# A change to a kernel

A Trainium2 kernel in raw Bass. Each change is traced through the code before it is run; then its result is given, and at the end why.

## The kernel

This version passes the check below.

~~~python
from contextlib import ExitStack
import numpy as np
import concourse.bass as bass
from concourse import mybir
F32 = mybir.dt.float32
F32R = mybir.dt.float32r
I32 = mybir.dt.int32
ALU = mybir.AluOpType
ACT = mybir.ActivationFunctionType
P = 128
BATCH = 512
BT = BATCH // P
FIELDS = 40
DIM = 64
DENSE = 16
PAIRS = FIELDS * (FIELDS - 1) // 2
KP = FIELDS // 2
SP_ = KP // 2
H1, H2 = 512, 256
BLOCKS = 4
PER_CHUNK = 16
X_RING = 4
LOOKED_UP = 2
CODE_RING = 4
G_RING = 4
W_RING = 4
RAW_RING = 4
P_RING = 3
DVE_SPLITS = 50
LAG = 1
STEPS = 3
LOOK = 3
def pair(i, j):
    return i * FIELDS - i * (i + 1) // 2 + j - i - 1
def plan_groups():
    groups = []
    for k in reversed(range(KP)):
        for M in range(k // 2 + 1, SP_):
            groups.append((k, [(i, (pair(i, 2 * m), pair(i, 2 * m + 1)), m)
                               for m in (2 * M, 2 * M + 1) for i in (2 * k, 2 * k + 1)]))
        if k % 2 == 0:
            own = [(2 * c, (None, pair(2 * c, 2 * c + 1)), c) for c in (k, k + 1)]
            cross = [(i, (pair(i, 2 * k + 2), pair(i, 2 * k + 3)), k + 1) for i in (2 * k, 2 * k + 1)]
            groups.append((k, own + cross))
    return groups
GROUPS = plan_groups()
NG = len(GROUPS)
NU = NG // 2
CHUNKS = -(-NG // PER_CHUNK)
LAST_ROWS = 2 * (NG - PER_CHUNK * (CHUNKS - 1))
DENSE_AT = 32 * (BLOCKS - 1) + LAST_ROWS
AHEAD = 5
PARAMS_AT = 12
def arrival(k):
    return KP - 1 - k
def first_group(u):
    return next((n for n, (k, _) in enumerate(GROUPS) if arrival(k) >= u), NG)
def last_use(u):
    return first_group(u + 1 if u % 2 else u + 2) - 1
def order():
    u = 0
    for n in range(NG):
        while u < KP and first_group(u) - AHEAD <= n:
            yield "fields", u
            u += 1
        yield "group", n
def table_split(rows):
    used = max(d for d in range(1, P + 1) if rows % d == 0)
    return used, rows // used
def tower_kernel(nc, w_units, ids, ids_by_field, tables, dense, w1, b1, w2, b2, w3, out):
    with ExitStack() as ctx:
        def sb(name, shape, dt=F32):
            return ctx.enter_context(nc.sbuf_tensor(name, shape, dt))
        def ps(name, shape, dt=F32):
            return ctx.enter_context(nc.psum_tensor(name, shape, dt))
        def sem(name):
            return ctx.enter_context(nc.semaphore(name))
        ids_sb = sb("ids_sb", [P, FIELDS * BT], I32)
        ident = sb("ident", [P, P])
        looked_up = [2 * (KP - 1 - u) + f for u in range(LOOKED_UP) for f in range(2)]
        splits = {f: table_split(tables[f].shape[0]) for f in looked_up}
        small = {f: sb(f"small_{f}", [splits[f][0], splits[f][1], DIM]) for f in looked_up}
        ids_wide = sb("ids_wide", [P, len(looked_up), BATCH], I32)
        first_row = sb("first_row", [P, len(looked_up)], I32)
        first_row_f = sb("first_row_f", [P, len(looked_up)])
        codes = sb("codes", [P, CODE_RING, BATCH])
        halves = sb("halves", [P, 2 * (2 * PER_CHUNK - 1)])
        rows = sb("rows", [P, G_RING, BT, 2 * DIM])
        E = sb("E", [P, KP, BATCH])
        parts = sb("parts", [P, 2, 2, BATCH], F32R)
        x = sb("x", [P, X_RING, 2, 2, BATCH], F32R)
        w_raw = sb("w_raw", [P, RAW_RING, 2 * BLOCKS // 2 * P])
        w_high = sb("w_high", [P, 2, 2 * BLOCKS // 2 * P], F32R)
        w_low = sb("w_low", [P, 2, 2 * BLOCKS // 2 * P], F32R)
        w_hl = sb("w_hl", [P, W_RING, 2, 2 * BLOCKS // 2 * P], F32R)
        prod = sb("prod", [P, P_RING, BLOCKS, BATCH])
        z = sb("z", [P, CHUNKS, BATCH])
        w1_sb = sb("w1_sb", [P, CHUNKS, H1])
        w2_sb = sb("w2_sb", [P, H1 // P, H2])
        w3_sb = sb("w3_sb", [P, H2 // P])
        b1_sb = sb("b1_sb", [P, H1 // P])
        b2_sb = sb("b2_sb", [P, H2 // P])
        y_sb = sb("y_sb", [1, BATCH])
        h1 = E[:, 0:H1 // P, :]
        h2 = E[:, H1 // P:H1 // P + H2 // P, :]
        ps_t = ps("ps_t", [P, STEPS, 2, BATCH])
        ps_e = ps("ps_e", [P, BATCH])
        ps_z = ps("ps_z", [P, BATCH])
        free = [(2 * NG + s) % STEPS for s in range(STEPS)]
        h1_bank = [ps_e[:], ps_t[:, free[0], 0, :], ps_t[:, free[0], 1, :], ps_t[:, free[1], 0, :]]
        h2_bank = [ps_t[:, free[1], 1, :], ps_t[:, free[2], 0, :]]
        y_bank = ps_t[:, free[2], 1, :]
        e_bank = [ps_e[:], ps_t[:, STEPS - 1, 0, :], ps_t[:, STEPS - 1, 1, :]] + [ps_e[:]] * (KP - 3)
        ids_loaded = sem("ids_loaded")
        params_loaded = sem("params_loaded")
        wide_loaded = sem("wide_loaded")
        small_loaded = {f: sem(f"small_loaded{f}") for f in looked_up}
        first_row_ready = sem("first_row_ready")
        first_row_cast = sem("first_row_cast")
        code_ready = sem("code_ready")
        code_used = sem("code_used")
        ident_zeroed = sem("ident_zeroed")
        ident_ready = sem("ident_ready")
        halves_zeroed = sem("halves_zeroed")
        halves_ready = sem("halves_ready")
        rows_loaded = [sem(f"rows_loaded{i}") for i in range(G_RING)]
        transposed = sem("transposed")
        e_copied = sem("e_copied")
        high_ready = sem("high_ready")
        low_ready = sem("low_ready")
        x_loaded = [sem(f"x_loaded{i}") for i in range(X_RING)]
        raw_loaded = [sem(f"raw_loaded{i}") for i in range(RAW_RING)]
        w_high_ready = sem("w_high_ready")
        w_high_placed = sem("w_high_placed")
        w_low_dve = sem("w_low_dve")
        w_low_pool = sem("w_low_pool")
        w_low_placed = [sem(f"w_low_placed{i}") for i in range(W_RING)]
        step_done = sem("step_done")
        product_ready = sem("product_ready")
        group_reduced = sem("group_reduced")
        z_copied = sem("z_copied")
        z_tail_copied = sem("z_tail_copied")
        h1_summed = sem("h1_summed")
        h1_ready = sem("h1_ready")
        h2_summed = sem("h2_summed")
        h2_ready = sem("h2_ready")
        y_summed = sem("y_summed")
        y_ready = sem("y_ready")
        stored = sem("stored")
        code_list = [[(f, c) for c in range(max(splits[f][1] for f in looked_up[2 * u:2 * u + 2]))
                      for f in looked_up[2 * u:2 * u + 2] if c < splits[f][1]] for u in range(LOOKED_UP)]
        def wait_low(eng, m):
            if m < DVE_SPLITS:
                eng.wait_ge(w_low_dve, m + 1)
            else:
                eng.wait_ge(w_low_pool, m + 1 - DVE_SPLITS)
        def wait_rows(eng, u):
            g = u - LOOKED_UP
            eng.wait_ge(rows_loaded[g % G_RING], 16 * 2 * BT * (g // G_RING + 1))
        def low_weights(eng, m):
            eng.wait_ge(w_high_ready, m + 1)
            if m >= 2:
                eng.wait_ge(w_low_placed[(m - 2) % W_RING], 32 * ((m - 2) // W_RING + 1))
            eng.tensor_tensor(w_low[:, m % 2, :], w_raw[:, m % RAW_RING, :], w_high[:, m % 2, :],
                              ALU.subtract).then_inc(w_low_dve if m < DVE_SPLITS else w_low_pool, 1)
        block = ctx.enter_context(nc.Block())
        @block.sync
        def _(sp):
            sp.dma_start(ids_sb[:], ids).then_inc(ids_loaded, 16)
            low = min(looked_up)
            sp.dma_start(ids_wide[:], ids_by_field[None, low:low + len(looked_up), :].to_broadcast(
                [P, len(looked_up), BATCH])).then_inc(wide_loaded, 16)
            for f in looked_up:
                sp.dma_start(small[f][:], tables[f].rearrange("(p c) n -> p c n", p=splits[f][0])).then_inc(
                    small_loaded[f], 16)
            def load_params():
                for c in range(CHUNKS):
                    sp.dma_start(w1_sb[:, c, :], w1[c]).then_inc(params_loaded, 16)
                sp.dma_start(z[DENSE_AT:DENSE_AT + DENSE, CHUNKS - 1, :], dense).then_inc(params_loaded, 16)
                sp.dma_start(w2_sb[:], w2).then_inc(params_loaded, 16)
                sp.dma_start(w3_sb[:], w3).then_inc(params_loaded, 16)
                sp.dma_start(b1_sb[:], b1).then_inc(params_loaded, 16)
                sp.dma_start(b2_sb[:], b2).then_inc(params_loaded, 16)
            def load_weights(m):
                if m >= RAW_RING:
                    wait_low(sp, m - RAW_RING)
                    sp.wait_ge(w_high_placed, 2 * (m - RAW_RING) + 2)
                sp.dma_start(w_raw[:, m % RAW_RING, :], w_units[m]).then_inc(raw_loaded[m % RAW_RING], 16)
            def place_low(m):
                wait_low(sp, m)
                if m >= W_RING:
                    sp.wait_ge(step_done, 4 * (m - W_RING) + 4)
                for odd, (src, dst) in enumerate(((0, DIM), (DIM, 0))):
                    sp.dma_start(w_hl[dst:dst + DIM, m % W_RING, odd, :].bitcast(F32),
                                 w_low[src:src + DIM, m % 2, :].bitcast(F32)).then_inc(
                                     w_low_placed[m % W_RING], 16)
            def spread_parts(u):
                if u >= X_RING:
                    sp.wait_ge(step_done, 2 * last_use(u - X_RING) + 2)
                sp.wait_ge(high_ready, u + 1)
                sp.wait_ge(low_ready, u + 1)
                for f in range(2):
                    for half in (0, DIM):
                        sp.dma_start(x[half:half + DIM, u % X_RING, f, :, :].bitcast(F32),
                                     parts[f * DIM:(f + 1) * DIM, u % 2, :, :].bitcast(F32)).then_inc(
                                         x_loaded[u % X_RING], 16)
            for m in range(RAW_RING):
                load_weights(m)
            for m in range(LOOK):
                place_low(m)
                load_weights(m + RAW_RING)
            for kind, at in order():
                if kind == "fields":
                    spread_parts(at)
                    if at == PARAMS_AT:
                        load_params()
                elif at % 2 == 0 and at // 2 + LOOK < NU:
                    place_low(at // 2 + LOOK)
                    if at // 2 + LOOK + RAW_RING < NU:
                        load_weights(at // 2 + LOOK + RAW_RING)
            sp.wait_ge(y_ready, 1)
            sp.dma_start(out, y_sb[:]).then_inc(stored, 16)
            sp.wait_ge(stored, 16)
        @block.gpsimd
        def _(pool):
            pool.memset(ident[:], 0.0).then_inc(ident_zeroed, 1)
            pool.wait_ge(ident_zeroed, 1)
            pool.affine_select(out=ident[:], in_=ident[:], compare_op=ALU.not_equal, fill=1.0, base=0,
                               pattern=[[-1, P]], channel_multiplier=1).then_inc(ident_ready, 1)
            for i, f in enumerate(looked_up):
                pool.iota(first_row[:, i:i + 1], pattern=[[0, 1]], base=0,
                          channel_multiplier=splits[f][1]).then_inc(first_row_ready, 1)
            pool.wait_ge(ids_loaded, 16)
            def gather(u):
                k = KP - 1 - u
                g = u - LOOKED_UP
                if g >= G_RING:
                    pool.wait_ge(transposed, g - G_RING + 1)
                for f in range(2):
                    for b in range(BT):
                        col = (2 * k + f) * BT + b
                        pool.indirect_dma_start(
                            rows[:, g % G_RING, b, f * DIM:(f + 1) * DIM], None, tables[2 * k + f],
                            bass.IndirectOffsetOnAxis(ap=ids_sb[:, col:col + 1], axis=0),
                        ).then_inc(rows_loaded[g % G_RING], 16)
            for u in range(LOOKED_UP, KP):
                gather(u)
        @block.scalar
        def _(act):
            def high_weights(m):
                act.wait_ge(raw_loaded[m % RAW_RING], 16 * (m // RAW_RING + 1))
                if m >= 2:
                    wait_low(act, m - 2)
                act.activation(w_high[:, m % 2, :], w_raw[:, m % RAW_RING, :], ACT.Copy).then_inc(w_high_ready, 1)
                if m >= W_RING:
                    act.wait_ge(step_done, 4 * (m - W_RING) + 4)
                for odd, at in enumerate((0, DIM)):
                    act.activation(w_hl[at:at + DIM, m % W_RING, odd, :], w_raw[at:at + DIM, m % RAW_RING, :],
                                   ACT.Copy).then_inc(w_high_placed, 1)
            def split_fields(u):
                if u < LOOKED_UP:
                    act.wait_ge(code_used, sum(len(codes_of) for codes_of in code_list[:u + 1]))
                else:
                    act.wait_ge(transposed, u - LOOKED_UP + 1)
                act.activation(E[:, KP - 1 - u, :], e_bank[u], ACT.Copy).then_inc(e_copied, 1)
                if u >= 2:
                    act.wait_ge(x_loaded[(u - 2) % X_RING], 64 * ((u - 2) // X_RING + 1))
                act.activation(parts[:, u % 2, 0, :], e_bank[u], ACT.Copy).then_inc(high_ready, 1)
            def copy_z(c):
                if c < CHUNKS - 1:
                    act.wait_ge(group_reduced, PER_CHUNK * (c + 1))
                    act.activation(z[:, c, :], ps_z[:], ACT.Copy).then_inc(z_copied, 1)
                else:
                    act.wait_ge(group_reduced, NG)
                    top = 32 * (BLOCKS - 1)
                    act.activation(z[0:top, c, :], ps_z[0:top, :], ACT.Copy).then_inc(z_copied, 1)
            for m in range(LOOK):
                high_weights(m)
            for kind, at in order():
                if kind == "fields":
                    split_fields(at)
                elif kind == "group":
                    if at % 2 == 0 and at // 2 + LOOK < NU:
                        high_weights(at // 2 + LOOK)
                    if at >= LAG and (at - LAG) % PER_CHUNK == PER_CHUNK - 1:
                        copy_z((at - LAG) // PER_CHUNK)
            copy_z(CHUNKS - 1)
            act.wait_ge(params_loaded, 16 * (CHUNKS + 5))
            for m in range(H1 // P):
                act.wait_ge(h1_summed, m + 1)
                act.activation(h1[:, m, :], h1_bank[m], ACT.Relu, bias=b1_sb[:, m:m + 1]).then_inc(h1_ready, 1)
            for m in range(H2 // P):
                act.wait_ge(h2_summed, m + 1)
                act.activation(h2[:, m, :], h2_bank[m], ACT.Relu, bias=b2_sb[:, m:m + 1]).then_inc(h2_ready, 1)
            act.wait_ge(y_summed, 1)
            act.activation(y_sb[:], y_bank[0:1, :], ACT.Copy).then_inc(y_ready, 1)
        @block.vector
        def _(dve):
            dve.memset(halves[:], 0.0).then_inc(halves_zeroed, 1)
            mid = 2 * (PER_CHUNK - 1)
            dve.wait_ge(halves_zeroed, 1)
            dve.memset(halves[0:DIM, mid:mid + 1], 1.0).then_inc(halves_ready, 1)
            dve.memset(halves[DIM:P, mid + 1:mid + 2], 1.0).then_inc(halves_ready, 1)
            low = min(looked_up)
            dve.wait_ge(first_row_ready, len(looked_up))
            dve.tensor_copy(first_row_f[:], first_row[:]).then_inc(first_row_cast, 1)
            dve.wait_ge(first_row_cast, 1)
            dve.wait_ge(wide_loaded, 16)
            def low_fields(u):
                dve.wait_ge(high_ready, u + 1)
                dve.tensor_tensor(parts[:, u % 2, 1, :], e_bank[u], parts[:, u % 2, 0, :],
                                  ALU.subtract).then_inc(low_ready, 1)
            weights_split = 0
            def encode(u):
                nonlocal weights_split
                before = sum(len(codes_of) for codes_of in code_list[:u])
                for j, (f, c) in enumerate(code_list[u], start=before):
                    if u == 1 and j - before == CODE_RING + 2:
                        low_fields(0)
                    if u == 0 and j - before >= CODE_RING + 2 and j % 2 == 0 and weights_split < LOOK:
                        low_weights(dve, weights_split)
                        weights_split += 1
                    if j >= CODE_RING:
                        dve.wait_ge(code_used, j - CODE_RING + 1)
                    used, i = splits[f][0], looked_up.index(f)
                    dve.tensor_scalar(codes[0:used, j % CODE_RING, :], ids_wide[0:used, f - low, :], float(c),
                                      first_row_f[0:used, i:i + 1], ALU.subtract, ALU.is_equal).then_inc(
                                          code_ready, 1)
            def multiply(n):
                slot = n % P_RING
                if n >= P_RING:
                    dve.wait_ge(group_reduced, n - P_RING + 1)
                blocks = GROUPS[n][1]
                for s in range(2):
                    m0, m1 = blocks[2 * s][2], blocks[2 * s + 1][2]
                    dve.wait_ge(e_copied, arrival(min(m0, m1)) + 1)
                    dve.wait_ge(step_done, 2 * n + s + 1)
                    if m0 == m1:
                        multiplier = E[:, m0, None, :].to_broadcast([P, 2, BATCH])
                    else:
                        multiplier = E[:, m0:m0 + 2, :]
                    dve.tensor_tensor(prod[:, slot, 2 * s:2 * s + 2, :], ps_t[:, (2 * n + s) % STEPS, :, :], multiplier,
                                      ALU.mult).then_inc(product_ready, 1)
            for u in range(LOOKED_UP):
                encode(u)
            for kind, at in order():
                if kind == "fields":
                    if at:
                        low_fields(at)
                else:
                    if at % 2 == 0 and at // 2 + LOOK < min(NU, DVE_SPLITS):
                        low_weights(dve, at // 2 + LOOK)
                    multiply(at)
            dve.wait_ge(group_reduced, NG)
            top = 32 * (BLOCKS - 1)
            dve.tensor_copy(z[top:top + LAST_ROWS, CHUNKS - 1, :],
                            ps_z[top:top + LAST_ROWS, :]).then_inc(z_tail_copied, 1)
        @block.tensor
        def _(pe):
            def look_up_fields(u):
                before = sum(len(codes_of) for codes_of in code_list[:u])
                for j, (f, c) in enumerate(code_list[u], start=before):
                    if c == 0:
                        pe.wait_ge(small_loaded[f], 16)
                    pe.wait_ge(code_ready, j + 1)
                    half = f % 2 * DIM
                    last = pe.matmul(e_bank[u][half:half + DIM, :], small[f][:, c, :],
                                     codes[0:splits[f][0], j % CODE_RING, :],
                                     start=(c == 0), stop=(c == splits[f][1] - 1)).then_inc(code_used, 1)
            def transpose_fields(u):
                wait_rows(pe, u)
                if u >= 3:
                    pe.wait_ge(low_ready, u if u > 3 else 1)
                for b in range(BT):
                    last = pe.transpose(e_bank[u][:, b * P:(b + 1) * P], rows[:, (u - LOOKED_UP) % G_RING, b, :],
                                        ident[:])
                last.then_inc(transposed, 1)
            def products(n):
                m = n // 2
                pe.wait_ge(w_high_placed, 2 * m + 2)
                pe.wait_ge(w_low_placed[m % W_RING], 32 * (m // W_RING + 1))
                k, blocks = GROUPS[n]
                for s in range(2):
                    step = 2 * n + s
                    if step >= STEPS:
                        pe.wait_ge(product_ready, step - STEPS + 1)
                    for j in range(2):
                        b = 2 * s + j
                        i = blocks[b][0]
                        u = arrival(i // 2)
                        pe.wait_ge(x_loaded[u % X_RING], 64 * (u // X_RING + 1))
                        col = (n % 2 * 2 + b // 2) * P
                        for part in range(2):
                            last = pe.matmul(ps_t[:, step % STEPS, j, :], w_hl[:, m % W_RING, b % 2, col:col + P],
                                             x[:, u % X_RING, i % 2, part, :],
                                             start=(part == 0), stop=(part == 1))
                    last.then_inc(step_done, 1)
            def reduce(n):
                pe.wait_ge(product_ready, 2 * n + 2)
                c, q = divmod(n, PER_CHUNK)
                if c >= 1 and q == 0:
                    pe.wait_ge(z_copied, c)
                at = 2 * (PER_CHUNK - 1 - q)
                for b in range(BLOCKS):
                    last = pe.matmul(ps_z[32 * b:32 * b + 32, :], halves[:, at:at + 32],
                                     prod[:, n % P_RING, b, :], start=(q == 0),
                                     stop=(q == PER_CHUNK - 1 or n == NG - 1))
                last.then_inc(group_reduced, 1)
            pe.wait_ge(ident_ready, 1)
            pe.wait_ge(halves_ready, 2)
            for kind, at in order():
                if kind == "fields":
                    look_up_fields(at) if at < LOOKED_UP else transpose_fields(at)
                else:
                    products(at)
                    if at >= LAG:
                        reduce(at - LAG)
            for n in range(NG - LAG, NG - 1):
                reduce(n)
            pe.wait_ge(params_loaded, 16 * (CHUNKS + 5))
            pe.wait_ge(z_copied, CHUNKS - 1)
            pe.wait_ge(low_ready, KP)
            def sum_h1(m, c0, c1):
                for c in range(c0, c1):
                    used = DENSE_AT + DENSE if c == CHUNKS - 1 else P
                    last = pe.matmul(h1_bank[m], w1_sb[0:used, c, m * P:(m + 1) * P], z[0:used, c, :],
                                     start=(c == 0), stop=(c == CHUNKS - 1))
                return last
            for m in range(3):
                sum_h1(m, 0, CHUNKS - 1)
            reduce(NG - 1)
            for m in range(3, H1 // P):
                sum_h1(m, 0, CHUNKS - 1)
            pe.wait_ge(z_copied, CHUNKS)
            pe.wait_ge(z_tail_copied, 1)
            for m in range(H1 // P):
                sum_h1(m, CHUNKS - 1, CHUNKS).then_inc(h1_summed, 1)
            for c in range(H1 // P):
                pe.wait_ge(h1_ready, c + 1)
                for m in range(H2 // P):
                    last = pe.matmul(h2_bank[m], w2_sb[:, c, m * P:(m + 1) * P], h1[:, c, :],
                                     start=(c == 0), stop=(c == H1 // P - 1))
                    if c == H1 // P - 1:
                        last.then_inc(h2_summed, 1)
            for c in range(H2 // P):
                pe.wait_ge(h2_ready, c + 1)
                last = pe.matmul(y_bank[0:1, :], w3_sb[:, c:c + 1], h2[:, c, :],
                                 start=(c == 0), stop=(c == H2 // P - 1))
            last.then_inc(y_summed, 1)
def z_rows():
    at = np.full((CHUNKS, P), -1)
    for n, (_, blocks) in enumerate(GROUPS):
        for b, (_, halves, _) in enumerate(blocks):
            for h, p in enumerate(halves):
                if p is not None:
                    at[n // PER_CHUNK, 32 * b + 2 * (n % PER_CHUNK) + h] = p
    at[CHUNKS - 1, DENSE_AT:DENSE_AT + DENSE] = PAIRS + np.arange(DENSE)
    return at
def kernel(**inputs):
    from concourse import bacc
    from concourse.bass_utils import run_bass_kernel_spmd
    a = {k: np.asarray(v) for k, v in inputs.items()}
    f32 = a["L0_rec_W"].dtype
    w = np.concatenate([a["L0_rec_W"], np.zeros((1, DIM, DIM), f32)])
    rows = [[[PAIRS if p is None else p for p in halves] for _, halves, _ in blocks] for _, blocks in GROUPS]
    w_units = w[np.array(rows).reshape(NU, 2, 2, 2, 2)].transpose(0, 3, 5, 1, 2, 4, 6)
    w1 = np.concatenate([a["W_top1"], np.zeros((1, H1), f32)])[z_rows()]
    arrays = {
        "w_units": w_units.reshape(NU, P, 2 * BLOCKS // 2 * P),
        "ids_t": a["ids"].reshape(BT, P, FIELDS).transpose(1, 2, 0).reshape(P, FIELDS * BT),
        "ids_by_field": a["ids"].T,
        "dense_t": a["dense_ctx"].T,
        "w1": w1,
        "b1": a["b_top1"].reshape(H1 // P, P).T,
        "w2": a["W_top2"].reshape(H1 // P, P, H2).transpose(1, 0, 2),
        "b2": a["b_top2"].reshape(H2 // P, P).T,
        "w3": a["W_top3"].reshape(H2 // P, P).T,
    }
    for f in range(FIELDS):
        arrays[f"tbl_{f}"] = a[f"tbl_{f}"]
    arrays = {f"in_{k}": np.ascontiguousarray(v) for k, v in arrays.items()}
    nc = bacc.Bacc("TRN2", target_bir_lowering=False, num_devices=1)
    ap = {k: nc.dram_tensor(k, v.shape, mybir.dt.from_np(v.dtype), kind="ExternalInput").ap()
          for k, v in arrays.items()}
    out = nc.dram_tensor("out_y", (1, BATCH), F32, kind="ExternalOutput").ap()
    tower_kernel(nc, ap["in_w_units"], ap["in_ids_t"], ap["in_ids_by_field"], [ap[f"in_tbl_{f}"] for f in range(FIELDS)],
                 ap["in_dense_t"], ap["in_w1"], ap["in_b1"], ap["in_w2"], ap["in_b2"], ap["in_w3"], out)
    r = run_bass_kernel_spmd(nc, [arrays], core_ids=[0])
    return r.results[0]["out_y"].reshape(BATCH, 1)
~~~

## The check

Each version is built for the chip and then run in the instruction-level simulator with its race detector on. The run must end, and the outputs must be finite and agree with the reference within bounds. A version can fail by a data race, a semaphore race, a deadlock, NaN or inf, wrong values, a read of memory that it has not written, or a refusal by the build. The simulator fills memory that was never written with NaN and refuses most reads of bytes that still belong to an earlier tile. The race detector takes semaphore waits and drains, with what follows from them, as order. Queue order serves between TensorE's matmuls and transposes, except in the row-tile case below; on another engine it does not order a compute instruction's write after an earlier compute instruction's read, whatever the distance. It also counts as data races, when nothing orders them, two engines on one PSUM bank and 32-partition quadrant, reads included; two matmuls from different row tiles of one tiling mode into one bank and quadrant; and two Pool instructions in which different Q7 cores both read or both write the same 16 partitions, the cores being counted from each operand's start partition. A wait on an engine's compute instruction covers its earlier compute instructions. Most reads of SBUF or PSUM bytes last written under another tensor's name are refused, padding included.

## Change 1, to the kernel above

~~~diff
--- before.py
+++ after.py
@@ -19,14 +19,16 @@
 H1, H2 = 512, 256
 BLOCKS = 4
 PER_CHUNK = 16
+PARTS_RING = 4
+FIRST = 4
 X_RING = 4
 LOOKED_UP = 2
-CODE_RING = 4
+CODE_RING = 7
 G_RING = 4
 W_RING = 4
 RAW_RING = 4
-P_RING = 3
-DVE_SPLITS = 50
+P_RING = 4
+DVE_SPLITS = 33
 LAG = 1
 STEPS = 3
 LOOK = 3
@@ -49,18 +51,22 @@
 CHUNKS = -(-NG // PER_CHUNK)
 LAST_ROWS = 2 * (NG - PER_CHUNK * (CHUNKS - 1))
 DENSE_AT = 32 * (BLOCKS - 1) + LAST_ROWS
+LATE = 2
+EARLY_AHEAD = (5, 5, 5, 5, 4, 4, 4, 4, 4, 4)
 AHEAD = 5
 PARAMS_AT = 12
 def arrival(k):
     return KP - 1 - k
 def first_group(u):
     return next((n for n, (k, _) in enumerate(GROUPS) if arrival(k) >= u), NG)
+def new_turns(n):
+    return [u for u in range(KP) if first_group(u) == n]
 def last_use(u):
     return first_group(u + 1 if u % 2 else u + 2) - 1
-def order():
+def order(late=0):
     u = 0
     for n in range(NG):
-        while u < KP and first_group(u) - AHEAD <= n:
+        while u < KP and first_group(u) - (AHEAD - late if u >= len(EARLY_AHEAD) else EARLY_AHEAD[u]) <= n:
             yield "fields", u
             u += 1
         yield "group", n
@@ -79,21 +85,29 @@
         ident = sb("ident", [P, P])
         looked_up = [2 * (KP - 1 - u) + f for u in range(LOOKED_UP) for f in range(2)]
         splits = {f: table_split(tables[f].shape[0]) for f in looked_up}
-        small = {f: sb(f"small_{f}", [splits[f][0], splits[f][1], DIM]) for f in looked_up}
-        ids_wide = sb("ids_wide", [P, len(looked_up), BATCH], I32)
         first_row = sb("first_row", [P, len(looked_up)], I32)
         first_row_f = sb("first_row_f", [P, len(looked_up)])
-        codes = sb("codes", [P, CODE_RING, BATCH])
         halves = sb("halves", [P, 2 * (2 * PER_CHUNK - 1)])
         rows = sb("rows", [P, G_RING, BT, 2 * DIM])
         E = sb("E", [P, KP, BATCH])
-        parts = sb("parts", [P, 2, 2, BATCH], F32R)
+        parts = sb("parts", [P, PARTS_RING, 2, BATCH], F32R)
         x = sb("x", [P, X_RING, 2, 2, BATCH], F32R)
-        w_raw = sb("w_raw", [P, RAW_RING, 2 * BLOCKS // 2 * P])
-        w_high = sb("w_high", [P, 2, 2 * BLOCKS // 2 * P], F32R)
-        w_low = sb("w_low", [P, 2, 2 * BLOCKS // 2 * P], F32R)
-        w_hl = sb("w_hl", [P, W_RING, 2, 2 * BLOCKS // 2 * P], F32R)
+        w_raw = sb("w_raw", [P, RAW_RING, BLOCKS * P])
+        w_high = sb("w_high", [P, 2, BLOCKS * P], F32R)
+        w_low = sb("w_low", [P, 2, BLOCKS * P], F32R)
+        w_hl = sb("w_hl", [P, W_RING, 2, BLOCKS * P], F32R)
         prod = sb("prod", [P, P_RING, BLOCKS, BATCH])
+        scratch = prod[:].rearrange("p a b n -> p (a b n)")
+        small, at = {}, 0
+        for f in looked_up:
+            used, c = splits[f]
+            small[f] = scratch[0:used, at:at + c * DIM].rearrange("p (c n) -> p c n", c=c)
+            at += c * DIM
+        ids_wide = scratch[:, at:at + len(looked_up) * BATCH].bitcast(I32).rearrange(
+            "p (f n) -> p f n", f=len(looked_up))
+        at += len(looked_up) * BATCH
+        codes = scratch[:, at:at + CODE_RING * BATCH].rearrange(
+            "p (c n) -> p c n", c=CODE_RING)
         z = sb("z", [P, CHUNKS, BATCH])
         w1_sb = sb("w1_sb", [P, CHUNKS, H1])
         w2_sb = sb("w2_sb", [P, H1 // P, H2])
@@ -113,7 +127,7 @@
         e_bank = [ps_e[:], ps_t[:, STEPS - 1, 0, :], ps_t[:, STEPS - 1, 1, :]] + [ps_e[:]] * (KP - 3)
         ids_loaded = sem("ids_loaded")
         params_loaded = sem("params_loaded")
-        wide_loaded = sem("wide_loaded")
+        wide_loaded = [sem(f"wide_loaded{u}") for u in range(LOOKED_UP)]
         small_loaded = {f: sem(f"small_loaded{f}") for f in looked_up}
         first_row_ready = sem("first_row_ready")
         first_row_cast = sem("first_row_cast")
@@ -167,12 +181,12 @@
         @block.sync
         def _(sp):
             sp.dma_start(ids_sb[:], ids).then_inc(ids_loaded, 16)
-            low = min(looked_up)
-            sp.dma_start(ids_wide[:], ids_by_field[None, low:low + len(looked_up), :].to_broadcast(
-                [P, len(looked_up), BATCH])).then_inc(wide_loaded, 16)
-            for f in looked_up:
-                sp.dma_start(small[f][:], tables[f].rearrange("(p c) n -> p c n", p=splits[f][0])).then_inc(
-                    small_loaded[f], 16)
+            for u in range(LOOKED_UP):
+                sp.dma_start(ids_wide[:, 2 * u:2 * u + 2, :], ids_by_field[None, looked_up[2 * u]:looked_up[2 * u] + 2, :].
+                             to_broadcast([P, 2, BATCH])).then_inc(wide_loaded[u], 16)
+                for f in looked_up[2 * u:2 * u + 2]:
+                    sp.dma_start(small[f], tables[f].rearrange("(p c) n -> p c n", p=splits[f][0])).then_inc(
+                        small_loaded[f], 16)
             def load_params():
                 for c in range(CHUNKS):
                     sp.dma_start(w1_sb[:, c, :], w1[c]).then_inc(params_loaded, 16)
@@ -202,16 +216,23 @@
                 for f in range(2):
                     for half in (0, DIM):
                         sp.dma_start(x[half:half + DIM, u % X_RING, f, :, :].bitcast(F32),
-                                     parts[f * DIM:(f + 1) * DIM, u % 2, :, :].bitcast(F32)).then_inc(
+                                     parts[f * DIM:(f + 1) * DIM, u % PARTS_RING, :, :].bitcast(F32)).then_inc(
                                          x_loaded[u % X_RING], 16)
             for m in range(RAW_RING):
                 load_weights(m)
+            spread_parts(0)
+            for m in range(2):
+                place_low(m)
+            for u in range(1, FIRST):
+                spread_parts(u)
+            for m in range(2, LOOK):
+                place_low(m)
             for m in range(LOOK):
-                place_low(m)
                 load_weights(m + RAW_RING)
-            for kind, at in order():
+            for kind, at in order(LATE):
                 if kind == "fields":
-                    spread_parts(at)
+                    if at >= FIRST:
+                        spread_parts(at)
                     if at == PARAMS_AT:
                         load_params()
                 elif at % 2 == 0 and at // 2 + LOOK < NU:
@@ -245,6 +266,9 @@
                         ).then_inc(rows_loaded[g % G_RING], 16)
             for u in range(LOOKED_UP, KP):
                 gather(u)
+            wait_rows(pool, KP - 1)
+            for m in range(DVE_SPLITS, NU):
+                low_weights(pool, m)
         @block.scalar
         def _(act):
             def high_weights(m):
@@ -263,9 +287,10 @@
                 else:
                     act.wait_ge(transposed, u - LOOKED_UP + 1)
                 act.activation(E[:, KP - 1 - u, :], e_bank[u], ACT.Copy).then_inc(e_copied, 1)
-                if u >= 2:
-                    act.wait_ge(x_loaded[(u - 2) % X_RING], 64 * ((u - 2) // X_RING + 1))
-                act.activation(parts[:, u % 2, 0, :], e_bank[u], ACT.Copy).then_inc(high_ready, 1)
+                old = u - PARTS_RING
+                if old >= 0:
+                    act.wait_ge(x_loaded[old % X_RING], 64 * (old // X_RING + 1))
+                act.activation(parts[:, u % PARTS_RING, 0, :], e_bank[u], ACT.Copy).then_inc(high_ready, 1)
             def copy_z(c):
                 if c < CHUNKS - 1:
                     act.wait_ge(group_reduced, PER_CHUNK * (c + 1))
@@ -274,11 +299,16 @@
                     act.wait_ge(group_reduced, NG)
                     top = 32 * (BLOCKS - 1)
                     act.activation(z[0:top, c, :], ps_z[0:top, :], ACT.Copy).then_inc(z_copied, 1)
-            for m in range(LOOK):
+            for m in range(2):
+                high_weights(m)
+            for u in range(FIRST):
+                split_fields(u)
+            for m in range(2, LOOK):
                 high_weights(m)
             for kind, at in order():
                 if kind == "fields":
-                    split_fields(at)
+                    if at >= FIRST:
+                        split_fields(at)
                 elif kind == "group":
                     if at % 2 == 0 and at // 2 + LOOK < NU:
                         high_weights(at // 2 + LOOK)
@@ -301,29 +331,25 @@
             dve.wait_ge(halves_zeroed, 1)
             dve.memset(halves[0:DIM, mid:mid + 1], 1.0).then_inc(halves_ready, 1)
             dve.memset(halves[DIM:P, mid + 1:mid + 2], 1.0).then_inc(halves_ready, 1)
-            low = min(looked_up)
             dve.wait_ge(first_row_ready, len(looked_up))
             dve.tensor_copy(first_row_f[:], first_row[:]).then_inc(first_row_cast, 1)
             dve.wait_ge(first_row_cast, 1)
-            dve.wait_ge(wide_loaded, 16)
             def low_fields(u):
                 dve.wait_ge(high_ready, u + 1)
-                dve.tensor_tensor(parts[:, u % 2, 1, :], e_bank[u], parts[:, u % 2, 0, :],
+                dve.tensor_tensor(parts[:, u % PARTS_RING, 1, :], E[:, KP - 1 - u, :], parts[:, u % PARTS_RING, 0, :],
                                   ALU.subtract).then_inc(low_ready, 1)
-            weights_split = 0
             def encode(u):
-                nonlocal weights_split
                 before = sum(len(codes_of) for codes_of in code_list[:u])
+                dve.wait_ge(wide_loaded[u], 16)
                 for j, (f, c) in enumerate(code_list[u], start=before):
-                    if u == 1 and j - before == CODE_RING + 2:
+                    if u == 1 and j - before == CODE_RING:
                         low_fields(0)
-                    if u == 0 and j - before >= CODE_RING + 2 and j % 2 == 0 and weights_split < LOOK:
-                        low_weights(dve, weights_split)
-                        weights_split += 1
+                    if u == 1 and j - before in (CODE_RING + 1, CODE_RING + 4):
+                        low_weights(dve, (j - before - CODE_RING) // 4)
                     if j >= CODE_RING:
                         dve.wait_ge(code_used, j - CODE_RING + 1)
                     used, i = splits[f][0], looked_up.index(f)
-                    dve.tensor_scalar(codes[0:used, j % CODE_RING, :], ids_wide[0:used, f - low, :], float(c),
+                    dve.tensor_scalar(codes[0:used, j % CODE_RING, :], ids_wide[0:used, i, :], float(c),
                                       first_row_f[0:used, i:i + 1], ALU.subtract, ALU.is_equal).then_inc(
                                           code_ready, 1)
             def multiply(n):
@@ -343,9 +369,13 @@
                                       ALU.mult).then_inc(product_ready, 1)
             for u in range(LOOKED_UP):
                 encode(u)
-            for kind, at in order():
+            for u in range(1, FIRST):
+                low_fields(u)
+            for m in range(2, LOOK):
+                low_weights(dve, m)
+            for kind, at in order(LATE):
                 if kind == "fields":
-                    if at:
+                    if at >= FIRST:
                         low_fields(at)
                 else:
                     if at % 2 == 0 and at // 2 + LOOK < min(NU, DVE_SPLITS):
@@ -370,25 +400,29 @@
             def transpose_fields(u):
                 wait_rows(pe, u)
                 if u >= 3:
-                    pe.wait_ge(low_ready, u if u > 3 else 1)
+                    pe.wait_ge(high_ready, u if u > 3 else 1)
                 for b in range(BT):
                     last = pe.transpose(e_bank[u][:, b * P:(b + 1) * P], rows[:, (u - LOOKED_UP) % G_RING, b, :],
                                         ident[:])
                 last.then_inc(transposed, 1)
             def products(n):
                 m = n // 2
-                pe.wait_ge(w_high_placed, 2 * m + 2)
-                pe.wait_ge(w_low_placed[m % W_RING], 32 * (m // W_RING + 1))
+                if n % 2 == 0:
+                    pe.wait_ge(w_high_placed, 2 * m + 2)
+                    pe.wait_ge(w_low_placed[m % W_RING], 32 * (m // W_RING + 1))
+                for u in new_turns(n):
+                    pe.wait_ge(x_loaded[u % X_RING], 64 * (u // X_RING + 1))
                 k, blocks = GROUPS[n]
                 for s in range(2):
                     step = 2 * n + s
+                    if step == STEPS - 1:
+                        pe.wait_ge(high_ready, 3)
                     if step >= STEPS:
                         pe.wait_ge(product_ready, step - STEPS + 1)
                     for j in range(2):
                         b = 2 * s + j
                         i = blocks[b][0]
                         u = arrival(i // 2)
-                        pe.wait_ge(x_loaded[u % X_RING], 64 * (u // X_RING + 1))
                         col = (n % 2 * 2 + b // 2) * P
                         for part in range(2):
                             last = pe.matmul(ps_t[:, step % STEPS, j, :], w_hl[:, m % W_RING, b % 2, col:col + P],
@@ -413,13 +447,13 @@
                     look_up_fields(at) if at < LOOKED_UP else transpose_fields(at)
                 else:
                     products(at)
-                    if at >= LAG:
-                        reduce(at - LAG)
-            for n in range(NG - LAG, NG - 1):
-                reduce(n)
+                    if at and at % 2 == 0:
+                        reduce(at - 2)
+                        reduce(at - 1)
+            reduce(NG - 2)
             pe.wait_ge(params_loaded, 16 * (CHUNKS + 5))
             pe.wait_ge(z_copied, CHUNKS - 1)
-            pe.wait_ge(low_ready, KP)
+            pe.wait_ge(high_ready, KP)
             def sum_h1(m, c0, c1):
                 for c in range(c0, c1):
                     used = DENSE_AT + DENSE if c == CHUNKS - 1 else P
@@ -466,7 +500,7 @@
     w_units = w[np.array(rows).reshape(NU, 2, 2, 2, 2)].transpose(0, 3, 5, 1, 2, 4, 6)
     w1 = np.concatenate([a["W_top1"], np.zeros((1, H1), f32)])[z_rows()]
     arrays = {
-        "w_units": w_units.reshape(NU, P, 2 * BLOCKS // 2 * P),
+        "w_units": w_units.reshape(NU, P, BLOCKS * P),
         "ids_t": a["ids"].reshape(BT, P, FIELDS).transpose(1, 2, 0).reshape(P, FIELDS * BT),
         "ids_by_field": a["ids"].T,
         "dense_t": a["dense_ctx"].T,
~~~

### Trace

1. Hunks in order.
- Constants: PARTS_RING=4, FIRST=4, CODE_RING 4→7, P_RING 3→4, DVE_SPLITS 50→33.
- `order(late)`, EARLY_AHEAD and `new_turns` alter the schedule.
- `small`, `ids_wide` and `codes` become views of `prod`; `parts` gets four slots; the w buffers keep their sizes.
- `wide_loaded` is split per u. SP issues spreads 0–3 and place_low in a new order.
- Pool gains `wait_rows` and `low_weights` for m=33..49.
- ACT: the wait on the old parts slot and the early order.
- DVE: `low_fields` reads `E`; `low_weights` sits inside encode(1).
- PE: `high_ready` replaces `low_ready`; weight and x waits are hoisted; reduces run in pairs.

2. Schedule numbers. The groups per k give first_group = 0,0,1,2,4,6,9,12,16,20,25,30,36,42,49,56,64,72,81,90, with NG=100, NU=50 and CHUNKS=7. With late=0 the fields come before groups 0 (u=0..4), 2, 5, 8, 12, 16, then 20, 25 … 85. With LATE=2 only u≥10 moves, to 22, 27, 33 … 87.

3. Space. `small`, `ids_wide` (8192 B) and `codes` (8192 B) go; `parts` and `prod` grow by 8192 B each. The SBUF total therefore falls by the size of the old `small`. Inside `prod` there are 8192 words: ids 2048, codes 3584, leaving 2560 for tables, which is 40 rows of 64 over the four tables. The table row counts are not printed, so that fit cannot be formed here. encode(1) likewise needs at least 12 codes for `in (CODE_RING + 1, CODE_RING + 4)` to issue low_weights(0) at 8 and (1) at 11. The older code already needed 11 in u=0 and 7 in u=1. Nothing printed contradicts either need.

4. Does multiply(0) overwrite lookup data in use? PE reads `small` and `codes` in look_up_fields(0) and (1), before products(0). multiply(0) waits `step_done` ≥ 1, and a wait on a PE instruction covers PE's earlier ones. The DVE's own reads of `ids_wide` are a write-after-read on one engine, which queue order does not cover. Each tensor_scalar increments code_ready, PE waits `code_ready, j + 1` for every j, then step_done returns to the DVE. The chain orders reads and code writes alike. The DMA fills are ordered through small_loaded (PE) and wide_loaded (DVE). All views carry the name `prod`, and every slot is fully rewritten before a reduce reads it.

5. Indices. looked_up is 38,39,36,37, and `ids_wide[:, 2u:2u+2]` loads that pair, so index i suits both ids and first_row. Code slot j%7 waits for code_used ≥ j−6, the exact reuse.

6. Start-up, a cycle? ACT: high_weights(0),(1), then split 0–3, then high_weights(2). SP: spread(0) needs low_ready 1, given in encode(1) after high_ready 1, which needs only u=0's lookups. place_low(0),(1) need low_weights inside encode(1), whose w_high_ready is already met. spreads 1–3 need low_fields 1–3, after encode. low_weights(2) needs w_high_ready 3 and w_low_placed[0] ≥ 32, both upstream. PE's transpose(4) needs high_ready 4, from splits 0–3, none of which waits on a group. split(4) waits x_loaded[0] ≥ 64, from spread(0). spread(4) waits step_done ≥ 2; group 0's weights and x turns 0 and 1 are already issued on SP. No cycle.

7. PSUM banks. u=0 and u≥3 use ps_e; u=1,2 use ps_t set 2. The DVE no longer reads e_bank, so ACT is the only reader, and high_ready follows both ACT reads. transpose(3) waits high_ready 1, and u>3 waits u. Step 2 waits high_ready 3 before writing set 2. At the end high_ready 20 frees ps_e for h1. Is h1's set 2 free? Its last reader is step 197's multiply; reduce(98) waits product_ready 198 first.

8. low_fields reads E. ACT copies E before the high part, so the high_ready wait covers it, and the fp32 copy gives the same values. Later Relu writes E: PE waits z_tail_copied, the DVE's last instruction, before any h1_summed. Ordered.

9. parts ring. For u=4, ACT waits spread(0)'s completion, itself issued after low_ready 1, so both DVE and DMA users of slot 0 are finished. The DVE's low half waits high_ready 5 behind that. For u=10 the wait is x_loaded[2] ≥ 128, spread(6). The x_loaded waits cannot be met by spread(u), which needs high_ready u+1 first.

10. x waits hoisted. new_turns(0)=[0,1], and each other turn waits at its first group. Even-k groups use k and k+1, whose turn came earlier. Reuse: spread(6) before group 5 waits step_done 8 (last_use(2)=3); spread(8) before 12 waits 18; spread(12) before 33 waits 50; spread(19) before 87 waits 128. All lie behind.

11. Paired reduces with P_RING 4. After products(a), a even, come reduces a−2 and a−1. products(a) needs multiply(a−1)'s first half, which needs group_reduced ≥ a−4; products(a+1) needs multiply(a), which needs ≥ a−3. Reduces a−4 and a−3 ran after products(a−2), so both hold. reduce(a−1) needs product_ready 2a, obtainable. Reduces 0–97 run in the loop, 98 after it, 99 later. copy_z(0) sits at ACT group 16 and waits 16, met after products(16); reduce(16), after products(18), waits z_copied 1. No blockage.

12. Late order against ACT. low_fields(10) before DVE group 22 needs split(10), placed at ACT group 20, whose transpose precedes PE group 20. low_fields(6) at group 5 needs transpose(6) after products(4), which needs product_ready 7 from multiply(3); that is earlier on the DVE.

13. Pool splits. Pool's last gather waits transposed ≥ 14, PE before group 51. low_weights(33) needs w_high_ready 34 (ACT group 60) and w_low_placed[3] ≥ 256 from place_low(31) at SP group 56. wait_low picks w_low_pool ≥ 1 for m=33. Slots of w_low are guarded by placement, w_high by ACT's wait_low(m−2), w_raw by SP's wait. Operands are SBUF only, all starting at partition 0, so PSUM and cross-core rules are untouched; the Trainium skill lists tensor_tensor among GPSIMD's work. Whether the builder treats float32r there differently is not shown; the difference is the same arithmetic.

14. Weighing. No unordered access or cycle is found. The riskiest new access is prod's first overwrite of the lookup views, closed by `pe.wait_ge(code_ready, j + 1)` followed by `dve.wait_ge(step_done, 2 * n + s + 1)`. What remains open is the unprinted table size for the scratch views and code counts. The forecast is that the version passes.

Verdict before the run: it passes the check (chance of passing: 83 in 100).

### Result

The version passed the check.

## Why change 1 passed

A near version deadlocked:

~~~text
DeadlockException: Deadlock detected!
simulate(): machine quiescent with 62 timeline(s) still parked — deadlock:
  core 0 I-1070: parked on SemWait { wait: SyncWait { sync_type: semaphore, id: 134, ant_name: Some("w_low_dve"), wait_mode: sem_ge_imm, wait_value: Some(1), wait_reg: None }, receive_overhead_ns: 8 }
  core 0 I-1520: parked on SemWait { wait: SyncWait { sync_type: semaphore, id: 122, ant_name: Some("high_ready"), wait_mode: sem_ge_imm, wait_value: Some(1), wait_reg: None }, receive_overhead_ns: 7 }
[cut]
~~~

From that version to this one (the hunks that bear on the fault; 6 others are left out):

~~~diff
--- before.py
+++ after.py
@@ -214,17 +217,20 @@
                     for half in (0, DIM):
                         sp.dma_start(x[half:half + DIM, u % X_RING, f, :, :].bitcast(F32),
-                                     parts[f * DIM:(f + 1) * DIM, u % 2, :, :].bitcast(F32)).then_inc(
+                                     parts[f * DIM:(f + 1) * DIM, u % PARTS_RING, :, :].bitcast(F32)).then_inc(
                                          x_loaded[u % X_RING], 16)
             for m in range(RAW_RING):
                 load_weights(m)
             spread_parts(0)
-            for m in range(LOOK):
+            for m in range(2):
                 place_low(m)
-            spread_parts(1)
+            for u in range(1, FIRST):
+                spread_parts(u)
+            for m in range(2, LOOK):
+                place_low(m)
             for m in range(LOOK):
                 load_weights(m + RAW_RING)
             for kind, at in order(LATE):
                 if kind == "fields":
-                    if at >= 2:
+                    if at >= FIRST:
                         spread_parts(at)
                     if at == PARAMS_AT:
@@ -293,9 +300,14 @@
                     top = 32 * (BLOCKS - 1)
                     act.activation(z[0:top, c, :], ps_z[0:top, :], ACT.Copy).then_inc(z_copied, 1)
-            for m in range(LOOK):
+            for m in range(2):
+                high_weights(m)
+            for u in range(FIRST):
+                split_fields(u)
+            for m in range(2, LOOK):
                 high_weights(m)
             for kind, at in order():
                 if kind == "fields":
-                    split_fields(at)
+                    if at >= FIRST:
+                        split_fields(at)
                 elif kind == "group":
                     if at % 2 == 0 and at // 2 + LOOK < NU:
@@ -325,5 +337,5 @@
             def low_fields(u):
                 dve.wait_ge(high_ready, u + 1)
-                dve.tensor_tensor(parts[:, u % 2, 1, :], E[:, KP - 1 - u, :], parts[:, u % 2, 0, :],
+                dve.tensor_tensor(parts[:, u % PARTS_RING, 1, :], E[:, KP - 1 - u, :], parts[:, u % PARTS_RING, 0, :],
                                   ALU.subtract).then_inc(low_ready, 1)
             def encode(u):
@@ -333,6 +345,6 @@
                     if u == 1 and j - before == CODE_RING:
                         low_fields(0)
-                    if u == 1 and 0 <= (j - before - CODE_RING - 1) < 3 * LOOK and (j - before - CODE_RING - 1) % 3 == 0:
-                        low_weights(dve, (j - before - CODE_RING - 1) // 3)
+                    if u == 1 and j - before in (CODE_RING + 1, CODE_RING + 4):
+                        low_weights(dve, (j - before - CODE_RING) // 4)
                     if j >= CODE_RING:
                         dve.wait_ge(code_used, j - CODE_RING + 1)
@@ -358,7 +370,11 @@
             for u in range(LOOKED_UP):
                 encode(u)
+            for u in range(1, FIRST):
+                low_fields(u)
+            for m in range(2, LOOK):
+                low_weights(dve, m)
             for kind, at in order(LATE):
                 if kind == "fields":
-                    if at:
+                    if at >= FIRST:
                         low_fields(at)
                 else:
~~~

The place most easily broken is the start-up ring of ACT and DVE. `high_weights(2)` waits `wait_low(act, m - 2)`, that is `w_low_dve` ≥ 1, from `low_weights(dve, 0)` inside `encode(1)`. That follows `low_fields(0)`, which waits `high_ready` ≥ 1, incremented by `split_fields(0)` on ACT. The rule comes from the code: a wait must not precede, on its own engine, the instruction that leads to its increment.

The near version ran `for m in range(LOOK): high_weights(m)` before any split, so ACT stopped at m=2. The message fits: I-1070 waits for `w_low_dve` 1 and is likely ACT, because SP stands at `spread_parts(0)` before any `place_low`. I-1520 waits for `high_ready` 1 and is likely DVE or SP; the message names no engine.

The passing version runs `for m in range(2): high_weights(m)`, then `split_fields` for `range(FIRST)`, then m=2. `low_weights(2)` had to leave `encode(1)` too. It needs `w_high_ready` 3, now after `split_fields(1)`, which waits for every code of `encode(1)`. The DVE therefore runs it after `low_fields` 1 to 3. Keeping it inside `encode(1)` with the new ACT order would also close a ring (not run).

The trace in hindsight. The forecast was right. Step 6 decided it: it gives ACT's order as "high_weights(0),(1), then split 0–3, then high_weights(2)" and finds each wait met upstream, the ring the near version closed. It does not spell out that high_weights(2) waits on low_weights(0), and step 14 names the prod overlay as riskiest instead.



Step 3 rested on unprinted table sizes and code counts, and step 13 on an unshown builder rule for float32r on Pool. The pass settles, for the check's inputs, that the views fit `prod`, that `encode(1)` has enough codes and that the Pool subtract is accepted by the build. It settles nothing about a chip run.

To carry over. When start-up work is reordered across engines whose rings wait on each other, follow each wait in the prologue back to its increment and check that no instruction on that chain stands behind the waiting one on its own queue, as `split_fields(0)` stood behind `high_weights(2)`.
